# A change to a kernel

A Trainium2 kernel in raw Bass. Each change is traced through the code before it is run; then its result is given, and at the end why.

## The inputs

The reference program's inputs, by name, type and shape:

~~~text
L0_attn_x: float32 [8, 1024, 256]
L0_attn_Wq: float32 [256, 256]
L0_attn_bq: float32 [256]
L0_attn_Wk: float32 [256, 256]
L0_attn_bk: float32 [256]
L0_attn_Wv: float32 [256, 256]
L0_attn_bv: float32 [256]
L0_attn_gamma: float32 [1]
L0_ffn_gate_w: float32 [256, 8]
L0_ffn_gate_b: float32 [8]
L0_ffn_expert_w: float32 [8, 256, 256]
L0_ffn_expert_b: float32 [8, 256]
L1_attn_Wqkv: float32 [768, 256]
L1_attn_Wproj: float32 [256, 256]
L1_attn_bproj: float32 [256]
L1_ffn_w_router: float32 [256]
L1_ffn_w_block: float32 [256, 256]
~~~

## The kernel

This version passes the check below. Parts that the changes do not touch are left out, as marked.

~~~python
import concourse.bass as bass
from concourse import mybir
from contextlib import ExitStack
def build_two_layer_postln(nc, x, wqk_t, bqk, wv, bv, gamma, gate_w, gate_b, expert_w, expert_b,
                           wqkv_t, wproj_t, bproj, w_router, w_block, consts, out,
                           scratch_qkv, scratch_o):
    fp32 = mybir.dt.float32
    fp16 = mybir.dt.float16
    ALU = mybir.AluOpType
    ACT = mybir.ActivationFunctionType
    X = mybir.AxisListType.X
    NB, C, D = x.shape
    P = 128
    T = C // P
    TP = T // 2
# ... lines 16 to 25 left out
    HI, LO = 0, 1
# ... lines 27 to 37 left out
    with ctx:
        def sb(name, shape, dt=fp32):
            return ctx.enter_context(nc.sbuf_tensor(name, shape, dt))
        def sem(name):
# ... lines 42 to 54 stand in the diff
        prob = sb("prob", [P, 2, 512])
        scores = prob[:, :, :].rearrange("p a n -> p (a n)")
        gelu = sb("gelu", [P, 2, D])
        shared = sb("shared", [P, 6 * D])
        part = sb("part", [P, 4, D])
# ... lines 60 to 113 left out
        mres = sb("mres", [P, T])
# ... lines 115 to 144 left out
        xs_hi = sem("xs_hi")
        xs_lo = sem("xs_lo")
        a_full = sem("a_full")
        a_free = [sem(f"a_free{i}") for i in range(2)]
        b_full = sem("b_full")
# ... lines 150 to 180 left out
        wt_ready = sem("wt_ready")
# ... lines 182 to 188 stand in the diff
        stored = [sem(f"stored{i}") for i in range(3)]
# ... lines 190 to 208 left out
        out_stored = [sem(f"out_stored{p}") for p in range(TP)]
        waits_held = sem("waits_held")
# ... lines 211 to 224 left out
        def a_filled(a, name):
            return a * UA + a_use(name) + 1
        def b_uses(b):
            return b * UB - (len(LATE) if b == NB - 1 else 0)
        def b_filled(b, name):
            return b_uses(b) + b_use(name) + 1
# ... lines 231 to 244 left out
        def later(n):
            return not (isinstance(n, int) and n == 0)
        def a_ps(name):
            return a_bank[a_use(name) % 2][:, :]
        def b_ps(name):
            return b_bank[b_use(name) % 2][:, :]
# ... lines 251 to 255 left out
        def late_full(b, name):
            return a_full if moved(b, name) else b_full
# ... lines 258 to 263 left out
        def late_ps(b, name):
            return a_ps(in_a(name)) if moved(b, name) else b_ps(name)
# ... lines 266 to 297 left out
        def turned(home, hf):
# ... lines 299 to 310 stand in the diff
            o = P * (sum(T - 1 - n for n in range(j)) + i - j - 1)
# ... lines 312 to 318 left out
        x_d = x.rearrange("b (t p) d -> b p t d", p=P)
        out_d = out.rearrange("b (t p) d -> b p t d", p=P)
# ... lines 321 to 335 left out
        def _(sp):
# ... lines 337 to 348 stand in the diff
            load(const[:, :], consts, w_first)
# ... lines 350 to 365 left out
            def b_f(b, k):
                if k % 2 == 0:
                    return
                ft = k // 2
                sp.wait_ge(b_free[b_ring(f"F{k - 1}")], b_read(b, f"F{k - 1}"))
                sp.sem_inc(waits_held, 1)
                sp.wait_ge(b_free[b_ring(f"F{k}")], b_read(b, f"F{k}"))
                sp.sem_inc(waits_held, 1)
                sp.dma_start(scratch_qkv[P * ft:P * (ft + 1)], slots[SLOT[ft]]).then_inc(stored[SLOT[ft]], 16)
# ... lines 375 to 410 left out
            def b_loadv(b):
# ... lines 412 to 414 left out
                if b < NB - 1:
                    for hf in range(2):
                        sp.wait_ge(q_turned[hf], b + 1)
                        sp.sem_inc(waits_held, 1)
                for r in range(T):
                    sp.dma_start(home_rows(v_home(b), r), v_src[:, :, r, :]).then_inc(v_loaded, 16)
            def b_loado(b):
                sp.wait_ge(b_free[b_ring("O2")], b_read(b, "O2"))
                sp.sem_inc(waits_held, 1)
                sp.wait_ge(b_free[b_ring("O3")], b_read(b, "O3"))
                sp.sem_inc(waits_held, 1)
# ... lines 426 to 428 left out
                sp.sem_inc(waits_held, 1)
# ... lines 430 to 432 left out
                        .then_inc(o_loaded, 16)
# ... lines 434 to 451 stand in the diff
            turn(1, None, None)
# ... lines 453 to 464 left out
        def _(pool):
            for s in a_free + b_free + m_free:
                pool.sem_inc(s, 1)
# ... lines 468 to 481 left out
            def ln(n, k, side):
                pool.wait_ge((a_mv, b_mv)[side], 8 * n + k + 1)
                pool.sem_inc(waits_held, 1)
                pool.tensor_scalar(nm[side][:, k, :], mv[side][:, k, :, 0], -1.0, None, ALU.mult)
                pool.tensor_scalar(ve[side][:, k, :], mv[side][:, k, :, 1], EPS_LN, None, ALU.add)\
                    .then_inc(ve_sem[side], 1)
                pool.wait_ge(ve_sem[side], 8 * n + k + 1)
                pool.tensor_tensor(rs[side][:, k, :], ve[side][:, k, :], half[:, 0:2], ALU.pow)\
                    .then_inc(dev_sem[side], 1)
                pool.wait_ge(dev_sem[side], 8 * n + k + 1)
                pool.tensor_tensor(nm[side][:, k, :], nm[side][:, k, :], rs[side][:, k, :], ALU.mult)\
                    .then_inc((a_rs, b_rs)[side], 1)
# ... lines 494 to 500 stand in the diff
                pool.tensor_tensor(part[:, 0:2, :], part[:, 0:2, :], part[:, 2:4, :], ALU.add)\
                    .then_inc(part_sum, 1)
                pool.wait_ge(part_sum, 2 * T * a + 2 * t + 1)
                pool.tensor_tensor(part[:, 0, :], part[:, 0, :], part[:, 1, :], ALU.add)\
# ... lines 505 to 511 stand in the diff
                pool.sem_inc(waits_held, 1)
                pool.tensor_tensor(prod[:, 0, :], prod[:, 0, :], prod[:, 1, :], ALU.add).then_inc(t_sum, 1)
                pool.wait_ge(t_sum, 2 * a + 1)
                pool.wait_ge(t_row, a + 1)
                pool.tensor_tensor(prod[0:1, 0, :], prod[0:1, 0, :], prow, ALU.add).then_inc(t_sum, 1)
# ... lines 517 to 530 stand in the diff
                pool.tensor_copy(v_rows[hf].rearrange("p (s c) h -> p s c h", c=8),
                                 turned(v_home(b), hf)).then_inc(v_turned[hf], 1)
# ... lines 533 to 539 stand in the diff
                pool.wait_ge(p_rec, 4 * b + q + 1)
                pr = prob[:, q % 2, :].rearrange("p (a g) -> p a g", g=H)
                pool.tensor_tensor(pr, pr, srec[:, q % 2, :, None].broadcast_to([P, 32, H]), ALU.mult)\
                    .then_inc(p_ready, 1)
# ... lines 544 to 550 stand in the diff
                    a_sum(b, 0)
# ... lines 552 to 571 left out
                if c is not None:
# ... lines 573 to 575 left out
                    ln(c, 3, 1)
                if a is not None:
                    a_norm(a)
                if b is not None:
                    a_sum(b, 5)
# ... lines 581 to 617 stand in the diff
            def closing(b, c):
# ... lines 619 to 668 left out
        def _(act):
            def copy(dst, src, scale=1.0):
                return act.activation(dst, src, ACT.Copy, scale=scale)
            def bias_rows():
                act.wait_ge(w_first, 16 * N_FIRST)
                copy(bvr[:, :, :], small[:, 1, :, None].broadcast_to([P, KD, P])).then_inc(bvr_ready, 1)
            def split_hi(ns):
                act.wait_ge(w_loaded, 16 * N_LOADS)
                act.wait_ge(init_p, 3)
                for w, src, scale in SPLITS[ns]:
                    copy(w[:, HI, :, :], src, scale).then_inc(w_hi, 1)
                if ns.stop is None:
                    copy(bproj16[0:1, :], rowin[0:1, 0:D])
                    copy(gb16[0:1, :], rowin[0:1, D:D + E], WS)
                    copy(rowtmp[32:33, 0:D], rowin[32:33, 0:D])
                    copy(rowtmp[32:33, D:D + E], rowin[32:33, D:D + E], WS).then_inc(w_hi, 1)
            def a_xs(a, p):
                pair = slice(2 * p, 2 * p + 2)
# ... lines 687 to 693 stand in the diff
                    act.wait_ge(m_full, 32 * (a - 1) + 8 * (p + 1))
                copy(pair_cols(at, HI, p),
                     a_ps(name).rearrange("p (k n) -> p k n", k=KD)).then_inc(at_hi, 1)
            def a_gram(a, m):
                act.wait_ge(a_full, a_filled(a, f"GRAM{m}"))
                copy(gram[:, m, :], a_ps(f"GRAM{m}")[:, 0:D + 1]).then_inc(a_free[a_ring(f"GRAM{m}")], 1)
            def a_iq(a):
                act.wait_ge(a_full, a_filled(a, "IQCS"))
                copy(iq[:, :], a_ps("IQCS")[:, 0:D]).then_inc(iq_copied, 1)
            def a_m(a):
                act.wait_ge(m32_ready, a + 1)
                copy(m16[:, HI, :, :].rearrange("p k n -> p (k n)"), m32).then_inc(m_hi, 1)
            def a_cb(a):
                act.wait_ge(a_free[a_ring("CB")], a_read(a, "CB"))
                copy(c16[0:1, :], c32[0:1, :])
                copy(rowtmp[32:33, 0:D], c32[32:33, :]).then_inc(c_hi, 1)
# ... lines 710 to 715 left out
            def b_tx(b, p):
                act.wait_ge(b_full, b_filled(b, f"TX{p}"))
                copy(pair_cols(bt, HI, p),
                     b_ps(f"TX{p}").rearrange("p (k n) -> p k n", k=KD)).then_inc(bt_hi, 1)
            def b_f(b, k):
                act.wait_ge(b_full, b_filled(b, f"F{k}"))
                if k // 2 in (2, 4, 5):
                    act.wait_ge(*f_stored(b, (0, 1, 0, 0, 1, 2)[k // 2]))
                copy(f_part(k, HI), f_psum(k)).then_inc(f_hi, 1)
# ... lines 725 to 752 left out
            def b_tz(b, p):
                act.wait_ge(late_full(b, f"TZ{p}"), late_filled(b, f"TZ{p}"))
                copy(pair_cols(ct, HI, p),
                     late_ps(b, f"TZ{p}").rearrange("p (k n) -> p k n", k=KD)).then_inc(ct_hi, 1)
            def b_rout(b, h):
                act.wait_ge(late_full(b, f"ROUT{h}"), late_filled(b, f"ROUT{h}"))
                copy(scores[:, 512 * h:512 * (h + 1)], late_ps(b, f"ROUT{h}")).then_inc(late_free(b, f"ROUT{h}"), 1)
            def b_ff(b, p):
                act.wait_ge(ff_full, 4 * b + p + 1)
                act.wait_ge(ranked, b + 1)
                if p > 0:
                    act.wait_ge(gelu_used, 4 * b + p)
                act.activation(gelu[:, :, :].rearrange("p t n -> p (t n)"), m_bank[p][:, :],
                               ACT.Gelu_apprx_tanh, scale=1.0 / WS).then_inc(ff_read, 1)
            def normalise(dsts, srcs, k, side):
                for t in range(2):
                    ins = act.activation(dsts[t], srcs[t], ACT.Identity, bias=nm[side][:, k, t:t + 1],
                                         scale=rs[side][:, k, t:t + 1])
# ... lines 771 to 780 stand in the diff
                act.wait_ge(wt_ready, a + 1)
                if t == 0 and later(a):
                    act.wait_ge(*f_stored(a - 1, 3))
                for q in (2, 3):
                    act.wait_ge(m_full, 32 * a + 4 * t + q + 1)
                    if q == 2 and t >= 1:
                        act.wait_ge(moe_ready, T * a + t)
                    for h in range(2):
                        ins = copy(part[:, 2 * (q - 2) + h, :], m_bank[q][:, D * h:D * (h + 1)],
                                   wexp[:, t, 2 * q + h:2 * q + h + 1])
                    ins.then_inc(m_free[q], 1)
                act.wait_ge(m_free[3], T * a + t + 2)
# ... lines 793 to 811 stand in the diff
                if rs.start == 0:
                    act.wait_ge(q_turned[1], b + 1)
                for r in range(rs.start, rs.stop):
                    ins = copy(blockdiag[:, 1, :, DH * r:DH * (r + 1)], q_rows(b, 1), mask[:, r:r + 1])
# ... lines 816 to 823 left out
            def b_gelu(b, p):
# ... lines 825 to 830 stand in the diff
                act.wait_ge(q_loaded, 16 * T * (b + 1))
                copy(q_rows(b, hf).rearrange("p (s c) h -> p s c h", c=8),
                     turned(q_home(b), hf)).then_inc(q_turned[hf], 1)
            def turn(a, b, c):
# ... lines 835 to 916 left out
                if c is not None:
                    b_ff(c, 0)
                if a is not None:
                    a_cb(a)
                if b is not None:
# ... lines 922 to 990 stand in the diff
# ... lines 991 to 1093 left out
        def _(dve):
# ... lines 1095 to 1113 left out
            def pair_stats(srcs, n, k, side):
                if k > 0 or side == 0 and later(n):
                    dve.wait_ge((a_mv, b_mv)[side], 8 * n + k)
                for t in range(2):
                    ins = dve.bn_stats(stats[side][:, t, :], srcs[t])
                ins.then_inc(bn_done[side], 1)
                dve.wait_ge(bn_done[side], 8 * n + k + 1)
                dve.sem_inc(waits_held, 1)
                for t in range(2):
                    ins = dve.bn_aggr(mv[side][:, k, t, :], stats[side][:, t, :])
                ins.then_inc((a_mv, b_mv)[side], 1)
# ... lines 1125 to 1127 left out
            def a_tx(a, p):
                to_at_lo(a, f"TX{p}", p, p)
# ... lines 1130 to 1169 left out
            def a_m32(a):
                dve.wait_ge(a_full, a_filled(a, "M"))
# ... lines 1172 to 1180 left out
            def a_m16(a):
                dve.wait_ge(m_hi, a + 1)
                split_lo(m16[:, LO, :, :].rearrange("p k n -> p (k n)"), m32,
                         m16[:, HI, :, :].rearrange("p k n -> p (k n)")).then_inc(m_lo, 1)
# ... lines 1185 to 1190 stand in the diff
                dve.wait_ge(a_full, a_filled(a, f"AP{p}"))
                src = [a_ps(f"AP{p}")[:, D * t:D * (t + 1)] for t in range(2)]
                pair_stats(src, a, p, 0)
            def a_gate(a):
                dve.wait_ge(a_full, a_filled(a, "GATE"))
# ... lines 1196 to 1199 left out
                dve.tensor_tensor(gl[:, :, :], ps, bc(gs), ALU.subtract).then_inc(a_free[a_ring("GATE")], 1)
                dve.wait_ge(gexp, a + 1)
                dve.tensor_reduce(gs[:, :], ge[:, :, :], X, ALU.add).then_inc(v_step_a, 1)
# ... lines 1203 to 1211 left out
                dve.tensor_reduce(gs[:, :], gsel[:, 0, :, :], X, ALU.add).then_inc(v_step_a, 1)
                dve.wait_ge(v_step_a, done_a.next(a))
                dve.scalar_tensor_tensor(out=gr[:, :], in0=gs[:, :], scalar=0.0, in1=gs[:, :],
                                              op0=ALU.is_equal, op1=ALU.add).then_inc(v_step_a, 1)
# ... lines 1216 to 1218 left out
            def a_wt(a):
                dve.wait_ge(wt_hi, a + 1)
                split_lo(w16t[T * E:P, :], a_ps("WT")[T * E:P, 0:P], w16t[T * E:P, :]).then_inc(a_free[a_ring("WT")], 1)
# ... lines 1222 to 1224 left out
                    .then_inc(wt_ready, 1)
# ... lines 1226 to 1238 stand in the diff
                    q = e // 2
                    if e % 2 == 0:
                        dve.wait_ge(m_full, 32 * a + 4 * t + q + 1)
                    ins = dve.scalar_tensor_tensor(out=dst, in0=m_bank[q][:, D * (e % 2):D * (e % 2 + 1)],
# ... lines 1243 to 1251 left out
                dve.wait_ge(m_free[1], T * a + t + 2)
# ... lines 1253 to 1259 stand in the diff
            def b_f(b, k):
                dve.wait_ge(f_hi, 12 * b + k + 1)
                split_lo(f_part(k, LO), f_psum(k), f_part(k, HI)).then_inc(b_free[b_ring(f"F{k}")], 1)
            def spread(dst_half, rows, rs):
# ... lines 1264 to 1283 left out
            def b_s(b, q):
# ... lines 1285 to 1289 left out
                dve.tensor_tensor(pr, ps, smax[:, :, None].broadcast_to([P, 32, H]),
                                          ALU.subtract).then_inc(b_free[b_ring(f"S{q}")], 1)
            def b_ssum(b, q):
                pr = prob[:, q % 2, :].rearrange("p (a g) -> p a g", g=H)
                dve.wait_ge(p_exp, 4 * b + q + 1)
                dve.tensor_reduce(ssum[:, :], pr, X, ALU.add).then_inc(v_step_b, 1)
                dve.wait_ge(v_step_b, done_b.next(b))
                dve.reciprocal(srec[:, q % 2, :], ssum[:, :]).then_inc(p_rec, 1)
            def b_pt(b, q):
                dve.wait_ge(pt_hi, 4 * b + q + 1)
                split_lo(pt_part(q, LO), b_ps(f"PT{q}"), pt_part(q, HI)).then_inc(b_free[b_ring(f"PT{q}")], 1)
            def b_o(b, q):
                dve.wait_ge(o_hi, 4 * b + q + 1)
# ... lines 1303 to 1315 stand in the diff
                    .then_inc(late_free(b, f"TZ{p}"), 1)
            def b_scol(b, h):
                dve.wait_ge(late_full(b, f"SCOL{h}"), late_filled(b, f"SCOL{h}"))
                dve.tensor_copy(scol[:, 4 * h:4 * h + 4], late_ps(b, f"SCOL{h}")[:, 0:4])\
                    .then_inc(late_free(b, f"SCOL{h}"), 1)
            def b_rank(b, t):
                if t == 0:
                    dve.wait_ge(late_free(b, "SCOL0"), late_read(b, "SCOL0"))
                    dve.wait_ge(late_free(b, "SCOL1"), late_read(b, "SCOL1"))
                    dve.sem_inc(waits_held, 1)
                    dve.wait_ge(late_free(b, "ROUT1"), late_read(b, "ROUT1"))
                    if b == NB - 2:
                        dve.sem_inc(waits_held, 1)
# ... lines 1329 to 1338 left out
            def b_bound(b):
                dve.wait_ge(compared, T * (b + 1))
                dve.tensor_reduce(rank[:, :], rowsum[:, :, :], X, ALU.add).then_inc(v_step_b, 1)
                dve.wait_ge(v_step_b, done_b.next(b))
                dve.tensor_tensor(rank[:, :], rank[:, :], keep_less_after, ALU.add).then_inc(v_step_b, 1)
                dve.wait_ge(v_step_b, done_b.next(b))
            def b_select(b):
                for h in range(2):
                    cols = slice(4 * h, 4 * h + 4)
                    dve.wait_ge(late_full(b, f"RANK{h}"), late_filled(b, f"RANK{h}"))
                    dve.tensor_tensor(msel[:, cols], late_ps(b, f"RANK{h}")[:, 0:4], rank[:, cols], ALU.is_lt)\
                        .then_inc(late_free(b, f"RANK{h}"), 1)
                dve.wait_ge(late_free(b, "RANK0"), late_read(b, "RANK0"))
                dve.wait_ge(late_free(b, "RANK1"), late_read(b, "RANK1"))
# ... lines 1353 to 1359 stand in the diff
                    ins = dve.scalar_tensor_tensor(out=rows[t], in0=gelus[t],
                                                   scalar=msel[:, 2 * p + t:2 * p + t + 1], in1=rows[t],
                                                   op0=ALU.mult, op1=ALU.add)
                ins.then_inc(gelu_used, 1)
                dve.wait_ge(gelu_used, 4 * b + p + 1)
                pair_stats(rows, b, 4 + p, 1)
# ... lines 1366 to 1381 left out
            def turn(a, b, c):
# ... lines 1383 to 1462 left out
                if a is not None:
                    a_m32(a)
                    a_tx(a, 2)
# ... lines 1466 to 1527 stand in the diff
                    a_bias(a, 0)
# ... lines 1529 to 1621 left out
        def _(pe):
# ... lines 1623 to 1628 left out
            def transpose_pair(ps, src, p):
                for k in range(KD):
                    for t in range(2):
                        ins = pe.transpose(ps[:, 2 * P * k + P * t:2 * P * k + P * (t + 1)],
                                           src[:, 2 * p + t, P * k:P * (k + 1)], ident)
                return ins
            def tok(t):
                return slice(P * t, P * (t + 1))
            pe.wait_ge(init_p, 3)
# ... lines 1638 to 1644 stand in the diff
                cols = slice(P * m, P * (m + 1))
                sum_of(a_ps(f"GRAM{m}")[:, 0:D],
                       [(xs[:, t, i, cols], xs[:, t, j, :]) for t in range(T) for i, j in PASSES])
                sum_of(a_ps(f"GRAM{m}")[:, D:D + 1],
                       [(xs[:, t, i, cols], ones16[:, :]) for t in range(T) for i in (HI, LO)])\
                    .then_inc(a_full, 1)
            def a_t(a, m):
# ... lines 1652 to 1654 left out
                sum_of(a_ps(f"T{m}"), [(gram[:, k, P * m:P * (m + 1)], wqk[:, k, :]) for k in range(KD)])\
                    .then_inc(a_full, 1)
# ... lines 1657 to 1684 left out
            def a_m(a):
# ... lines 1686 to 1690 left out
                ins.then_inc(a_full, 1)
            def a_cb(a):
                pe.wait_ge(a_free[a_ring("CB")], a_before(a, "CB"))
                sum_of(a_ps("CB")[:, 0:D], [(bvr[:, k, :], g1[:, k, :]) for k in range(KD)])\
                    .then_inc(a_full, 1)
            def a_ap(a, p):
                pe.wait_ge(m_lo, a + 1)
                pe.wait_ge(c_lo, a + 1)
                pe.wait_ge(a_free[a_ring(f"AP{p}")], a_before(a, f"AP{p}"))
                for t in range(2):
                    ins = sum_of(a_ps(f"AP{p}")[:, D * t:D * (t + 1)],
                                 split_terms(lambda k, i: at[:, k, i, tok(2 * p + t)],
                                             lambda k, j: m16[:, j, k, :]) + [(rows16[:, :], c16[:, :])])
                ins.then_inc(a_full, 1)
# ... lines 1705 to 1711 stand in the diff
                for t in range(T):
                    ins = sum_of(a_ps("GATE")[:, E * t:E * (t + 1)],
                                 split_terms(lambda k, i: at[:, k, i, tok(t)],
                                             lambda k, j: gw[:, j, k, :]) + [(rows16[:, :], gb16[:, :])])
                ins.then_inc(a_full, 1)
            def a_wt(a):
                pe.wait_ge(sel_ready, a + 1)
                pe.wait_ge(a_free[a_ring("WT")], a_before(a, "WT"))
                pe.sem_inc(waits_held, 1)
                pe.transpose(a_ps("WT")[:, 0:P], gsel[:, :, :, :].rearrange("p l t e -> p (l t e)"), ident)\
                    .then_inc(a_full, 1)
            def a_bias(a, p):
# ... lines 1724 to 1729 left out
                ins.then_inc(a_full, 1)
            def a_moe(a, t, qs=range(4)):
                for q in qs:
                    if t == 0 and later(a):
                        pe.wait_ge(ff_read, 4 * (a - 1) + q + 1)
                    pe.wait_ge(m_free[q], T * a + t + 1)
                    sum_of(m_bank[q][:, :], split_terms(lambda k, i: at[:, k, i, tok(t)],
                                                        lambda k, j: we[:, j, k, 512 * q:512 * (q + 1)]))\
                        .then_inc(m_full, 1)
# ... lines 1739 to 1745 stand in the diff
                pe.wait_ge(b_free[1 - b_ring(f"F{k}")], b_other(b, f"F{k}", (f"TX{2 * hf}", f"TX{2 * hf + 1}")))
                sum_of(b_ps(f"F{k}"), split_terms(lambda k, i: wqkv[:, i, k, P * ft:P * (ft + 1)],
                                                  lambda k, j: bt[:, k, j, 512 * hf:512 * (hf + 1)]))\
                    .then_inc(b_full, 1)
# ... lines 1750 to 1771 left out
            def b_o(b, q):
# ... lines 1773 to 1781 left out
                ins.then_inc(b_full, 1)
            def b_pr(b, p):
# ... lines 1784 to 1792 left out
                ins.then_inc(b_full, 1)
# ... lines 1794 to 1800 stand in the diff
                    pe.wait_ge(late_free(b, f"TZ{p}"), late_read(b, f"TZ{p}"))
                sum_of(late_ps(b, f"ROUT{h}"), split_terms(lambda k, i: wrt[:, i, k, :],
                                                     lambda k, j: ct[:, k, j, 512 * h:512 * (h + 1)]))\
                    .then_inc(late_full(b, f"ROUT{h}"), 1)
            def b_scol(b, h):
                pe.wait_ge(late_free(b, f"SCOL{h}"), late_read(b, f"SCOL{h}") - 1)
                pe.wait_ge(late_free(b, f"ROUT{h}"), late_read(b, f"ROUT{h}"))
                pe.sem_inc(waits_held, 1)
# ... lines 1809 to 1811 left out
                ins.then_inc(late_full(b, f"SCOL{h}"), 1)
# ... lines 1813 to 1819 left out
            def b_ff(b, p):
                pe.wait_ge(late_free(b, f"TZ{p}"), late_read(b, f"TZ{p}"))
                if b == NB - 1:
                    pe.wait_ge(ff_read, 4 * b + p + 1)
                pe.wait_ge(m_free[p], T * (min(b + 2, NB) if isinstance(b, int) else b + 2) + 1)
                for t in range(2):
                    ins = sum_of(m_bank[p][:, D * t:D * (t + 1)],
                                 split_terms(lambda k, i: ct[:, k, i, tok(2 * p + t)],
                                             lambda k, j: wblk[:, j, k, :]))
                ins.then_inc(ff_full, 1)
            def turn(a, b, c):
# ... lines 1831 to 1911 left out
                if b is not None:
                    b_tx(b, 1)
                if a is not None:
                    a_ap(a, 0)
                if b is not None:
# ... lines 1917 to 1928 stand in the diff
                if a is not None:
                    a_ty(a, 0)
# ... lines 1931 to 1962 stand in the diff
                    a_bias(a, 2)
# ... lines 1964 to 2052 left out
    D, HEADS, DH = 256, 16, 16
# ... lines 2054 to 2089 left out
~~~

## The check

Each version is built for the chip and then run in the instruction-level simulator with its race detector on. The run must end, and the outputs must be finite and agree with the reference within bounds. A version can fail by a data race, a semaphore race, a deadlock, NaN or inf, wrong values, a read of memory that it has not written, or a refusal by the build. The simulator fills memory that was never written with NaN and refuses most reads of bytes that still belong to an earlier tile.

## Change 1, to the kernel above

~~~diff
--- before.py
+++ after.py
@@ -42,13 +42,10 @@
             return ctx.enter_context(nc.semaphore(name))
         blockdiag = sb("blockdiag", [P, 2, P, P], fp16)
         keys = sb("keys", [P, H, 2 * P], fp16)
-        x_in = sb("x_in", [P, T, D])
+        xb = [sb(f"xb{i}", [P, T, D]) for i in range(3)]
         xs = sb("xs", [P, T, 2, D], fp16)
         xs_words = xs[:, :, :, :].rearrange("p t l n -> p (t l n)").bitcast(fp32)
         at = sb("at", [P, KD, 2, C], fp16)
-        x1 = sb("x1", [P, T, D])
-        x2 = x1
-        x3 = sb("x3", [P, T, D])
         bt = sb("bt", [P, KD, 2, C], fp16)
         ct = sb("ct", [P, KD, 2, C], fp16)
         stage = sb("stage", [P, 2, 2 * C], fp16)
@@ -182,7 +179,6 @@
         wt_hi = sem("wt_hi")
         x1_ready = sem("x1_ready")
         x2_ready = sem("x2_ready")
-        x3_copied = sem("x3_copied")
         bt_hi = sem("bt_hi")
         ct_hi = sem("ct_hi")
         f_hi = sem("f_hi")
@@ -299,12 +295,12 @@
             return home.rearrange("p (h s c) -> p s c h", h=H, c=16)[:, :, 8 * hf:8 * hf + 8, :]
         def q_rows(b, hf):
             return q_last if b == NB - 1 and hf == 0 else q_turns[hf]
-        def x3_of(b):
-            return x1 if b == NB - 1 else x3
+        def x_of(b):
+            return xb[b % 3]
         def beats_on(b):
             return flat_we[:, 2 * C:] if b == NB - 2 else beats_keys
         def gelu_of(b, p):
-            return x_in[:, 2 * p:2 * p + 2, :] if b >= NB - 2 else gelu[:, :, :]
+            return x_of(NB)[:, 2 * p:2 * p + 2, :] if b >= NB - 2 else gelu[:, :, :]
         def beats(b, j, i):
             if i == j:
                 return beats_in[:, P * i:P * (i + 1)]
@@ -337,12 +333,10 @@
             def load(dst, src, loaded=w_loaded):
                 sp.dma_start(dst, src).then_inc(loaded, 16)
             def load_x(a, p):
-                if later(a):
-                    sp.wait_ge(xs_lo, 4 * (a - 1) + p + 1)
+                if a >= 3:
+                    sp.wait_ge(out_stored[p], 16 * (a - 2))
                     sp.sem_inc(waits_held, 1)
-                    sp.wait_ge(a_full, a_filled(a - 1, f"TX{p}"))
-                    sp.sem_inc(waits_held, 1)
-                sp.dma_start(x_in[:, 2 * p:2 * p + 2, :], x_d[a][:, 2 * p:2 * p + 2, :])\
+                sp.dma_start(x_of(a)[:, 2 * p:2 * p + 2, :], x_d[a][:, 2 * p:2 * p + 2, :])\
                     .then_inc(x_ready[p], 16)
             for p in range(TP):
                 load_x(0, p)
@@ -434,18 +428,27 @@
             def turn(a, b, c):
                 if c is not None:
                     b_loado(c)
-                if a is not None:
+                if c is None:
                     for p in range(TP):
                         load_x(a, p)
                 if b == NB - 1:
                     b_loads(b)
                 elif b is not None:
+                    more = a is not None and c is not None
                     b_f(b, 1)
                     b_f(b, 3)
                     b_f(b, 5)
+                    if more:
+                        load_x(a, 0)
                     b_loadq(b)
+                    if more:
+                        load_x(a, 1)
                     b_f(b, 7)
+                    if more:
+                        load_x(a, 2)
                     b_f(b, 9)
+                    if more:
+                        load_x(a, 3)
                     b_f(b, 11)
                     b_loadk(b)
                     b_loadv(b)
@@ -494,7 +497,7 @@
             def a_xs(a, p):
                 pair = slice(2 * p, 2 * p + 2)
                 pool.wait_ge(xs_hi, 4 * a + p + 1)
-                pool.tensor_tensor(xs[:, pair, LO, :], x_in[:, pair, :], xs[:, pair, HI, :], ALU.subtract)\
+                pool.tensor_tensor(xs[:, pair, LO, :], x_of(a)[:, pair, :], xs[:, pair, HI, :], ALU.subtract)\
                     .then_inc(xs_lo, 1)
             def a_sum(a, t):
                 pool.wait_ge(parted, T * a + t + 1)
@@ -505,7 +508,7 @@
                     .then_inc(part_sum, 1)
                 pool.wait_ge(part_sum, 2 * T * a + 2 * t + 2)
                 pool.wait_ge(chained, T * a + t + 1)
-                pool.tensor_tensor(x1[:, t, :], x1[:, t, :], part[:, 0, :], ALU.add)\
+                pool.tensor_tensor(x_of(a)[:, t, :], x_of(a)[:, t, :], part[:, 0, :], ALU.add)\
                     .then_inc(moe_ready, 1)
             def a_tsum(a):
                 pool.wait_ge(t_prod, 2 * a + 2)
@@ -517,14 +520,6 @@
             def a_norm(a):
                 pool.wait_ge(a_free[a_ring("NORM")], a_read(a, "NORM"))
                 pool.tensor_tensor(inv[:, :], nrm[:, :], half[:, 0:4], ALU.pow).then_inc(inv_ready, 1)
-            def b_copy(b, p):
-                pool.wait_ge(x2_ready, 4 * b + p + 1)
-                pool.sem_inc(waits_held, 1)
-                if later(b):
-                    pool.wait_ge(out_stored[p], 16 * b)
-                    pool.sem_inc(waits_held, 1)
-                pool.tensor_copy(x3[:, 2 * p:2 * p + 2, :], x2[:, 2 * p:2 * p + 2, :])\
-                    .then_inc(x3_copied, 1)
             def b_turnv(b, hf):
                 pool.wait_ge(v_loaded, 16 * T * (b + 1))
                 pool.sem_inc(waits_held, 1)
@@ -533,7 +528,7 @@
             def b_res(b, p):
                 pool.wait_ge(ranked, b + 1)
                 pool.sem_inc(waits_held, 1)
-                pair = x3[:, 2 * p:2 * p + 2, :]
+                pair = x_of(b)[:, 2 * p:2 * p + 2, :]
                 pool.tensor_tensor(pair, pair, mres[:, 2 * p:2 * p + 2, None].broadcast_to([P, 2, D]), ALU.mult)\
                     .then_inc(x3_scaled, 1)
             def b_s(b, q):
@@ -544,7 +539,7 @@
             def b_store(b, p):
                 pool.wait_ge(y_ready, 4 * b + p + 1)
                 pool.sem_inc(waits_held, 1)
-                pool.dma_start(out_d[b][:, 2 * p:2 * p + 2, :], x3_of(b)[:, 2 * p:2 * p + 2, :])\
+                pool.dma_start(out_d[b][:, 2 * p:2 * p + 2, :], x_of(b)[:, 2 * p:2 * p + 2, :])\
                     .then_inc(out_stored[p], 16)
             def turn(a, b, c):
                 if b is not None:
@@ -581,37 +576,28 @@
                     ln(b, 6, 0)
                     a_sum(b, 6)
                     a_sum(b, 7)
+                if b is not None:
+                    ln(b, 7, 0)
                 if c is not None:
                     ln(c, 4, 1)
-                if b is not None:
-                    ln(b, 7, 0)
-                if c is not None:
+                if a is not None:
+                    ln(a, 0, 0)
+                if c is not None:
+                    b_store(c, 0)
                     ln(c, 5, 1)
-                    b_store(c, 0)
-                if a is not None:
-                    ln(a, 0, 0)
+                if a is not None:
+                    ln(a, 1, 0)
                 if c is not None:
                     b_store(c, 1)
-                if b is not None:
-                    b_copy(b, 0)
-                if a is not None:
-                    ln(a, 1, 0)
-                if c is not None:
                     ln(c, 6, 1)
-                if b is not None:
-                    b_copy(b, 1)
-                if c is not None:
                     ln(c, 7, 1)
                     b_store(c, 2)
+                if a is not None:
+                    ln(a, 2, 0)
+                    ln(a, 3, 0)
+                if c is not None:
                     b_store(c, 3)
-                if b is not None:
-                    b_copy(b, 2)
-                if a is not None:
-                    ln(a, 2, 0)
-                if b is not None:
-                    b_copy(b, 3)
-                if a is not None:
-                    ln(a, 3, 0)
+                if a is not None:
                     if a + 1 < NB:
                         for p in range(TP):
                             a_xs(a + 1, p)
@@ -687,7 +673,7 @@
                 act.wait_ge(x_ready[p], 16 * (a + 1))
                 if later(a):
                     act.wait_ge(a_full, a_filled(a - 1, "AP3"))
-                copy(xs[:, pair, HI, :], x_in[:, pair, :]).then_inc(xs_hi, 1)
+                copy(xs[:, pair, HI, :], x_of(a)[:, pair, :]).then_inc(xs_hi, 1)
             def to_at_hi(a, name, p, n):
                 act.wait_ge(a_full, a_filled(a, name))
                 if n < 4 and later(a):
@@ -771,10 +757,7 @@
                 return ins
             def a_apn(a, p):
                 act.wait_ge(a_rs, 8 * a + p + 1)
-                if later(a):
-                    act.wait_ge(b_full, b_filled(a - 1, f"TX{p}"))
-                    act.wait_ge(x3_copied, 4 * (a - 1) + p + 1)
-                normalise([x1[:, 2 * p + t, :] for t in range(2)],
+                normalise([x_of(a)[:, 2 * p + t, :] for t in range(2)],
                           [a_ps(f"AP{p}")[:, D * t:D * (t + 1)] for t in range(2)], p, 0)\
                     .then_inc(a_free[a_ring(f"AP{p}")], 1)
             def a_moe(a, t):
@@ -793,19 +776,19 @@
                 act.sem_inc(parted, 1)
             def a_ln2n(a, p):
                 act.wait_ge(a_rs, 8 * a + 4 + p + 1)
-                rows = [x2[:, 2 * p + t, :] for t in range(2)]
+                rows = [x_of(a)[:, 2 * p + t, :] for t in range(2)]
                 normalise(rows, rows, 4 + p, 0).then_inc(x2_ready, 1)
             def b_prn(b, p):
-                rows = [x3_of(b)[:, 2 * p + t, :] for t in range(2)]
+                rows = [x_of(b)[:, 2 * p + t, :] for t in range(2)]
                 act.wait_ge(b_rs, 8 * b + p + 1)
                 normalise(rows, rows, p, 1).then_inc(x3_ready, 1)
             def b_res(b, p):
                 act.wait_ge(ranked, b + 1)
                 for t in range(2):
-                    ins = copy(x3_of(b)[:, 2 * p + t, :], x3_of(b)[:, 2 * p + t, :], mres[:, 2 * p + t:2 * p + t + 1])
+                    ins = copy(x_of(b)[:, 2 * p + t, :], x_of(b)[:, 2 * p + t, :], mres[:, 2 * p + t:2 * p + t + 1])
                 ins.then_inc(x3_scaled, 1)
             def b_ffn(b, p):
-                rows = [x3_of(b)[:, 2 * p + t, :] for t in range(2)]
+                rows = [x_of(b)[:, 2 * p + t, :] for t in range(2)]
                 act.wait_ge(b_rs, 8 * b + 4 + p + 1)
                 normalise(rows, rows, 4 + p, 1).then_inc(y_ready, 1)
             def b_spreadq(b, rs, last=T // 2):
@@ -825,6 +808,8 @@
                 act.wait_ge(ff_full, 4 * b + p + 1)
                 if b == NB - 1:
                     act.wait_ge(gelu_used, 4 * (b - 1) + p + 1)
+                else:
+                    act.wait_ge(out_stored[p], 16 * (NB - 2))
                 act.activation(gelu_of(b, p).rearrange("p t n -> p (t n)"), m_bank[p][:, :],
                                ACT.Gelu_apprx_tanh, scale=1.0 / WS).then_inc(ff_read, 1)
             def b_turnq(b, hf):
@@ -922,69 +907,71 @@
                     b_tx(b, 0)
                 if a is not None:
                     to_at_hi(a, "TX3", 3, 3)
+                if b is not None:
+                    b_tx(b, 1)
+                    a_ln2n(b, 3)
                 if c is not None:
                     b_res(c, 1)
+                if b is not None:
+                    b_tx(b, 2)
+                    b_tx(b, 3)
+                if c is not None:
                     b_ff(c, 1)
                 if b is not None:
-                    b_tx(b, 1)
-                if c is not None:
+                    b_f(b, 0)
+                if c is not None:
+                    b_ffn(c, 0)
                     b_res(c, 2)
                     b_res(c, 3)
-                if c is not None:
-                    b_ffn(c, 0)
-                if b is not None:
-                    b_tx(b, 2)
-                    a_ln2n(b, 3)
+                if b is not None:
+                    b_f(b, 1)
+                if a is not None:
+                    a_apn(a, 0)
+                if b is not None:
+                    b_f(b, 2)
+                if c is not None:
+                    b_ff(c, 2)
+                if b is not None:
+                    b_f(b, 3)
                 if c is not None:
                     b_ffn(c, 1)
-                if b is not None:
-                    b_tx(b, 3)
-                if c is not None:
-                    b_ff(c, 2)
-                if b is not None:
-                    b_f(b, 0)
-                    b_f(b, 1)
+                if a is not None:
+                    to_at_hi(a, "TY0", 0, 4)
+                if b is not None:
+                    b_f(b, 4)
                 if c is not None:
                     b_ff(c, 3)
-                if a is not None:
-                    a_apn(a, 0)
-                if b is not None:
-                    b_f(b, 2)
+                if b is not None:
+                    b_f(b, 5)
+                if a is not None:
+                    a_apn(a, 1)
+                if b is not None:
+                    b_f(b, 6)
+                if a is not None:
+                    to_at_hi(a, "TY1", 1, 5)
                 if c is not None:
                     b_ffn(c, 2)
                 if b is not None:
-                    b_f(b, 3)
-                if a is not None:
-                    to_at_hi(a, "TY0", 0, 4)
-                    a_apn(a, 1)
-                if b is not None:
-                    b_f(b, 4)
+                    b_f(b, 7)
+                if a is not None:
+                    a_apn(a, 2)
+                if b is not None:
+                    b_f(b, 8)
                 if c is not None:
                     b_ffn(c, 3)
                 if b is not None:
-                    b_f(b, 5)
-                if a is not None:
-                    to_at_hi(a, "TY1", 1, 5)
-                if b is not None:
-                    b_f(b, 6)
-                if a is not None:
-                    a_apn(a, 2)
-                if b is not None:
-                    b_f(b, 7)
-                    b_f(b, 8)
+                    b_f(b, 9)
                 if a is not None:
                     to_at_hi(a, "TY2", 2, 6)
                     a_apn(a, 3)
                 if b is not None:
-                    b_f(b, 9)
+                    b_f(b, 10)
                 if a is not None:
                     to_at_hi(a, "TY3", 3, 7)
                 if b is not None:
-                    b_f(b, 10)
+                    b_f(b, 11)
                 if a is not None:
                     a_gate(a)
-                if b is not None:
-                    b_f(b, 11)
                 if a is not None:
                     if a + 1 < NB:
                         for p in range(TP - 1):
@@ -1185,6 +1172,7 @@
             def a_cb(a):
                 dve.wait_ge(a_full, a_filled(a, "CB"))
                 dve.tensor_tensor(c32[:, :], a_ps("CB")[:, 0:D], gt[:, :], ALU.mult).then_inc(a_free[a_ring("CB")], 1)
+            def a_cb_lo(a):
                 dve.wait_ge(c_hi, a + 1)
                 split_lo(c16[32:33, :], c32[32:33, :], rowtmp[32:33, 0:D]).then_inc(c_lo, 1)
             def a_ap(a, p):
@@ -1226,13 +1214,13 @@
             def a_bias(a, p):
                 dve.wait_ge(a_full, a_filled(a, f"BIAS{p}"))
                 for t in range(2):
-                    row = x1[:, 2 * p + t, :]
+                    row = x_of(a)[:, 2 * p + t, :]
                     ins = dve.scalar_tensor_tensor(out=row, in0=a_ps(f"BIAS{p}")[:, D * t:D * (t + 1)],
                                                    scalar=gs[:, 2 * p + t:2 * p + t + 1], in1=row,
                                                    op0=ALU.mult, op1=ALU.add)
                 ins.then_inc(a_free[a_ring(f"BIAS{p}")], 1)
             def a_moe(a, t):
-                dst = x1[:, t, :]
+                dst = x_of(a)[:, t, :]
                 if t % 2 == 0:
                     dve.wait_ge(a_free[a_ring(f"BIAS{t // 2}")], a_read(a, f"BIAS{t // 2}"))
                 for e in range(4):
@@ -1253,7 +1241,7 @@
                 dve.sem_inc(chained, 1)
             def a_ln2(a, p):
                 dve.wait_ge(moe_ready, T * a + 2 * p + 2)
-                pair_stats([x1[:, 2 * p + t, :] for t in range(2)], a, 4 + p, 0)
+                pair_stats([x_of(a)[:, 2 * p + t, :] for t in range(2)], a, 4 + p, 0)
             def b_tx(b, p):
                 dve.wait_ge(bt_hi, 4 * b + p + 1)
                 transposed_lo(pair_cols(bt, LO, p), b_ps(f"TX{p}"), pair_cols(bt, HI, p)).then_inc(b_free[b_ring(f"TX{p}")], 1)
@@ -1303,13 +1291,11 @@
                 split_lo(o_part(q, LO), o_psum(q), o_part(q, HI)).then_inc(b_free[b_ring(f"O{q}")], 1)
             def b_pr(b, p):
                 dve.wait_ge(b_full, b_filled(b, f"PR{p}"))
-                if b < NB - 1:
-                    dve.wait_ge(x3_copied, 4 * b + p + 1)
-                pair = x3_of(b)[:, 2 * p:2 * p + 2, :]
+                pair = x_of(b)[:, 2 * p:2 * p + 2, :]
                 dve.tensor_tensor(pair, b_ps(f"PR{p}").rearrange("p (t n) -> p t n", t=2),
                                           pair, ALU.add).then_inc(b_free[b_ring(f"PR{p}")], 1)
                 dve.wait_ge(b_free[b_ring(f"PR{p}")], b_read(b, f"PR{p}"))
-                pair_stats([x3_of(b)[:, 2 * p + t, :] for t in range(2)], b, p, 1)
+                pair_stats([x_of(b)[:, 2 * p + t, :] for t in range(2)], b, p, 1)
             def b_tz(b, p):
                 dve.wait_ge(ct_hi, 4 * b + p + 1)
                 transposed_lo(pair_cols(ct, LO, p), late_ps(b, f"TZ{p}"), pair_cols(ct, HI, p))\
@@ -1353,7 +1339,7 @@
                 dve.tensor_scalar(mres[:, :], msel[:, :], -1.0, 2.0, ALU.mult, ALU.add).then_inc(ranked, 1)
             def b_ff(b, p):
                 gelus = [gelu_of(b, p)[:, t, :] for t in range(2)]
-                rows = [x3_of(b)[:, 2 * p + t, :] for t in range(2)]
+                rows = [x_of(b)[:, 2 * p + t, :] for t in range(2)]
                 dve.wait_ge(x3_scaled, 4 * b + p + 1)
                 dve.wait_ge(ff_read, 4 * (b + 1) + p + 1)
                 for t in range(2):
@@ -1466,62 +1452,63 @@
                     a_m16(a)
                     a_cb(a)
                 if b is not None:
+                    a_ln2(b, 3)
+                if a is not None:
+                    a_cb_lo(a)
+                if b is not None:
                     b_tx(b, 0)
+                if a is not None:
+                    a_tx(a, 3)
+                if b is not None:
+                    b_tx(b, 1)
                 if c is not None:
                     b_ff(c, 0)
-                if b is not None:
-                    a_ln2(b, 3)
-                if a is not None:
-                    a_tx(a, 3)
+                if a is not None:
+                    a_ap(a, 0)
+                if b is not None:
+                    b_tx(b, 2)
+                    b_tx(b, 3)
+                    b_f(b, 0)
                 if c is not None:
                     b_ff(c, 1)
-                if b is not None:
-                    b_tx(b, 1)
-                if a is not None:
-                    a_ap(a, 0)
-                if b is not None:
-                    b_tx(b, 2)
                 if a is not None:
                     a_ap(a, 1)
                 if b is not None:
-                    b_tx(b, 3)
+                    b_f(b, 1)
+                    b_f(b, 2)
                 if c is not None:
                     b_ff(c, 2)
                 if b is not None:
-                    b_f(b, 0)
-                    b_f(b, 1)
-                if c is not None:
-                    b_ff(c, 3)
-                if b is not None:
-                    b_f(b, 2)
                     b_f(b, 3)
                 if a is not None:
                     to_at_lo(a, "TY0", 0, 4)
                 if b is not None:
                     b_f(b, 4)
                     b_f(b, 5)
+                if c is not None:
+                    b_ff(c, 3)
+                if b is not None:
+                    b_f(b, 6)
                 if a is not None:
                     to_at_lo(a, "TY1", 1, 5)
                     a_ap(a, 2)
                 if b is not None:
-                    b_f(b, 6)
+                    b_f(b, 7)
                 if a is not None:
                     a_ap(a, 3)
                 if b is not None:
-                    b_f(b, 7)
                     b_f(b, 8)
+                    b_f(b, 9)
                 if a is not None:
                     to_at_lo(a, "TY2", 2, 6)
                 if b is not None:
-                    b_f(b, 9)
+                    b_f(b, 10)
                 if a is not None:
                     to_at_lo(a, "TY3", 3, 7)
                 if b is not None:
-                    b_f(b, 10)
+                    b_f(b, 11)
                 if a is not None:
                     a_gate(a)
-                if b is not None:
-                    b_f(b, 11)
                 if a is not None:
                     a_wt(a)
                     a_wexp(a)
@@ -1638,7 +1625,7 @@
             def a_tx(a, p):
                 pe.wait_ge(x_ready[p], 16 * (a + 1))
                 pe.wait_ge(a_free[a_ring(f"TX{p}")], a_before(a, f"TX{p}"))
-                transpose_pair(a_ps(f"TX{p}"), x_in, p).then_inc(a_full, 1)
+                transpose_pair(a_ps(f"TX{p}"), x_of(a), p).then_inc(a_full, 1)
             def a_gram(a, m):
                 pe.wait_ge(xs_lo, 4 * (a + 1))
                 pe.wait_ge(a_free[a_ring(f"GRAM{m}")], a_before(a, f"GRAM{m}"))
@@ -1705,7 +1692,7 @@
             def a_ty(a, p):
                 pe.wait_ge(a_free[a_ring(f"TY{p}")], a_before(a, f"TY{p}"))
                 pe.wait_ge(a_free[1 - a_ring(f"TY{p}")], a_other(a, f"TY{p}", (f"AP{p}",)))
-                transpose_pair(a_ps(f"TY{p}"), x1, p).then_inc(a_full, 1)
+                transpose_pair(a_ps(f"TY{p}"), x_of(a), p).then_inc(a_full, 1)
             def a_gate(a):
                 pe.wait_ge(a_free[a_ring("GATE")], a_before(a, "GATE"))
                 pe.wait_ge(a_free[1 - a_ring("GATE")], a_other(a, "GATE", [f"TY{p}" for p in range(TP)]))
@@ -1739,7 +1726,7 @@
             def b_tx(b, p):
                 pe.wait_ge(x2_ready, 4 * b + p + 1)
                 pe.wait_ge(b_free[b_ring(f"TX{p}")], b_before(b, f"TX{p}"))
-                transpose_pair(b_ps(f"TX{p}"), x2, p).then_inc(b_full, 1)
+                transpose_pair(b_ps(f"TX{p}"), x_of(b), p).then_inc(b_full, 1)
             def b_f(b, k):
                 ft, hf = k // 2, k % 2
                 pe.wait_ge(b_free[b_ring(f"F{k}")], b_before(b, f"F{k}"))
@@ -1794,7 +1781,7 @@
             def b_tz(b, p):
                 pe.wait_ge(x3_ready, 4 * b + p + 1)
                 pe.wait_ge(late_free(b, f"TZ{p}"), late_read(b, f"TZ{p}") - 1)
-                transpose_pair(late_ps(b, f"TZ{p}"), x3_of(b), p).then_inc(late_full(b, f"TZ{p}"), 1)
+                transpose_pair(late_ps(b, f"TZ{p}"), x_of(b), p).then_inc(late_full(b, f"TZ{p}"), 1)
             def b_rout(b, h):
                 pe.wait_ge(late_free(b, f"ROUT{h}"), late_read(b, f"ROUT{h}") - 1)
                 for p in (2 * h, 2 * h + 1):
@@ -1917,12 +1904,14 @@
                     b_tx(b, 2)
                 if c is not None:
                     b_ff(c, 2)
-                    b_ff(c, 3)
-                if a is not None:
-                    a_ap(a, 1)
                 if b is not None:
                     b_tx(b, 3)
                     b_f(b, 0)
+                if c is not None:
+                    b_ff(c, 3)
+                if a is not None:
+                    a_ap(a, 1)
+                if b is not None:
                     b_f(b, 1)
                     b_f(b, 2)
                     b_f(b, 3)
@@ -1931,32 +1920,30 @@
                 if b is not None:
                     b_f(b, 4)
                     b_f(b, 5)
+                    b_f(b, 6)
                 if a is not None:
                     a_ty(a, 1)
                     a_ap(a, 2)
                 if b is not None:
-                    b_f(b, 6)
+                    b_f(b, 7)
                 if a is not None:
                     a_ap(a, 3)
                 if b is not None:
-                    b_f(b, 7)
                     b_f(b, 8)
+                    b_f(b, 9)
                 if a is not None:
                     a_ty(a, 2)
                 if b is not None:
-                    b_f(b, 9)
+                    b_f(b, 10)
                 if a is not None:
                     a_ty(a, 3)
                 if b is not None:
-                    b_f(b, 10)
+                    b_f(b, 11)
                 if a is not None:
                     a_gate(a)
-                if b is not None:
-                    b_f(b, 11)
-                if a is not None:
-                    a_moe(a, 0, (0,))
+                    a_moe(a, 0, (0, 1))
                     a_wt(a)
-                    a_moe(a, 0, (1, 2))
+                    a_moe(a, 0, (2,))
                     a_bias(a, 0)
                     a_bias(a, 1)
                     a_moe(a, 0, (3,))
~~~

### Trace

1. Hunks in order.
- Buffers: `x_in`, `x1`/`x2` and `x3` become `xb[0..2]`, each [P, T, D]. `x3_copied` goes. `x_of(b)` is `xb[b % 3]`, and the late gelu lands in `x_of(NB)`.
- SP: `load_x` loses its `xs_lo` and `a_full` waits and gains `out_stored[p]` for a >= 3. `turn` places the loads at new points.
- Pool: `b_copy` goes; the `ln` and `b_store` calls are reordered.
- ScalarE: `a_apn` loses two waits, the late gelu gains one, and the turn is reordered.
- VectorE: `a_cb` is split into `a_cb` and `a_cb_lo`; `b_pr` loses `x3_copied`; the turn is reordered.
- TensorE: source names change, the F calls move, and moe q=1 moves before `a_wt`.

2. Space. There were three [P, T, D] fp32 tensors (`x_in`, `x1`, `x3`), since `x2 = x1` is an alias. There are three now, so growth is zero.

3. Can raw x be overwritten while still read? `a_apn(a, p)` now writes the rows that `a_xs` and `a_tx` read. PE `a_gram` waits `xs_lo` >= 4(a+1), so all Pool reads are done. AP comes after GRAM and after TX on the `a_full` count. VectorE waits `a_filled(a, "AP{p}")`, Pool `ln` raises `a_rs`, and `a_apn` waits `a_rs` >= 8a+p+1. ScalarE's own `xs_hi` copies feed `xs_lo`. This chain covers all three readers.

4. Can `b_pr` overwrite x2 before its transpose reads it? It waits `b_full` for PR{p}, which follows TX{p} on PE's in-order matmul stream, and PE waited `x2_ready` before TX. That replaces the copy. The waits removed from `a_apn(a)` protected batch a-1's rows, which now sit in a different buffer.

5. Can load a hit batch a-3? For a=3 it waits `out_stored[p]` >= 16, for a=4 it waits 32, and for a=NB-1 it waits 16(NB-3). Each is the store of batch a-3, whose pair p goes out after the last writer, `b_ffn`. Earlier PE readers (`b_tz`) precede `ranked`. This reuse is closed.

6. Late gelu: `xb[NB % 3]` last held batch NB-3. The new wait is `out_stored[p]` >= 16*(NB-2), which is the stores of batches 0..NB-3. For b=NB-1 the wait on `gelu_used` remains. The bytes are free.

7. Do stores of one pair overlap on `out_stored[p]`, now that Pool no longer waits? Store(0,p) must meet SP's wait of 16 before load 3 is issued. Load 3 raises `x_ready[p]`, ScalarE reads it in `a_xs(3, p)`, and store(1,p) comes in the following turn. In the tail, store(NB-2,p) needs the gelu that waited 16*(NB-2). Ordered up to store(NB-2,p); after that only the total, 16*NB, is waited for.

8. Is there a cycle in the reordered turn? Take a=2, b=1, c=0.
- SP: F1, F3, F5, load(3,0), loadq, load(3,1), F7, load(3,2), F9, load(3,3), F11. Load(3,0) needs store(0,0), hence `y_ready` from `b_ffn(0,0)`, hence `ln(0,4,1)` after VectorE `b_ff(0,0)`.
- Pool has `ln(a,0,0)` before that store. It needs VectorE `a_ap(a,0)`, directly after `b_ff(c,0)`.
- ScalarE reaches `b_ffn(c,0)` after F0; PE issues F0 after `b_ff(c,2)` and TX3, neither of which needs SP's later loads.
- ScalarE F4 needs F part 0 stored, F8 part 1, and F10 part 2; all three stores precede load(3,0) on SP. `a_moe` needs part 3, whose store follows load(3,1), which needs `b_ffn(c,1)`, placed after F3.
- `ln(a,1,0)` comes after store(c,0) and before `a_apn(a,1)`. Store(c,2) needs `b_ffn(c,2)`, which ScalarE has before `a_apn(a,2)`. `ln(a,3,0)` precedes store(c,3).
No cycle shows in the printed lines.

9. The CB split: `c_lo` is still raised after `c_hi` >= a+1. Between the halves VectorE runs `a_ln2(b,3)`, which waits for `moe_ready` of the earlier batch. ScalarE's `a_cb` is independent of it. Moe q=1 early keeps the order 0,1,2,3 on `m_full`, so its counts hold.

10. Now the first loads, where `a >= 3` is false. SP runs `load_x(0, p)` for all p, then constant and weight loads, then `turn(1, None, None)`. There c is None, so `load_x(1, p)` is issued with no wait. The numbering (SP's a is one ahead) makes the next turn (2, 0, None); c is again None and `load_x(2, p)` comes before any `b_f` wait. All three do `.then_inc(x_ready[p], 16)` on the same semaphore.

11. Who separates these increments? The old lines did: load 1 waited `xs_lo` >= p+1, and that subtraction followed `xs_hi`, which followed `x_ready[p]` >= 16. Load 2 waited `xs_lo` >= 4+p+1. The consumers are unchanged: ScalarE waits `x_ready[p]` >= 16*(a+1), and so does PE `a_tx`.

12. Run by hand with p=0. Load 0 will give 16 increments, one per SDMA engine, and load 1 another 16. The Trainium skill's DMA page states that engines finish independently and that two DMAs in flight sharing a semaphore let an early finisher of the later one fill the count. If engines 0 to 7 finish both loads while 8 to 15 have finished neither, the value is 16. `x_ready[0] >= 16` passes with half of batch 0 missing. At 32, loads 1 and 2 mix likewise. Different buffers do not help: the wait protects `xb[0]`, but increments for `xb[1]` can meet it.

13. Could issue order on SP close this? The same page says completion is not FIFO per issuing engine, so it cannot. The left-out SP lines between the first load and `turn`, and after `turn(1, None, None)`, might hold a wait. None is printed, and the removed waits stood inside `load_x`. From a=3 on, the `out_stored` chain passes through consumers of load 2, so only the start is exposed.

14. Weighing. Buffer reuse, the late gelu and the engine orders hold on the printed lines. The ungated loads 0, 1 and 2 on each `x_ready[p]` let a wait be met by different increments, and this is reached at the first wait of batch 0. The stale read that could follow is its consequence on some schedules, while the ambiguous wait exists on every one. The forecast is a semaphore race on `x_ready`.

Verdict before the run: it fails with a semaphore race (chance of passing: 17 in 100).

### Result

The version failed with a semaphore race.

~~~text
SemaphoreRace: SP (I-89) increments semaphore 106:x_ready0 from 16 to 32 and is not ordered after Activation (I-2677)'s wait for it >= 16, which can be met by SP (I-52) (incremented it to 16) and also by this update: on hardware the wait may pass after either.
~~~

## Trying a fix

Steps 10 to 12 found this: SP I-52 is load 0 (`x_ready0` to 16), SP I-89 is load 1 (16 to 32), and I-2677 is ScalarE's wait in `a_xs(0, 0)`. While the loads share `x_ready[p]` and the consumers' waits stay at 16*(a+1), the repair must order each load's increments after the previous load's sixteen; SP itself can wait for those.

~~~diff
--- before.py
+++ after.py
@@ -334,4 +334,7 @@
                 sp.dma_start(dst, src).then_inc(loaded, 16)
             def load_x(a, p):
+                if later(a):
+                    sp.wait_ge(x_ready[p], 16 * a)
+                    sp.sem_inc(waits_held, 1)
                 if a >= 3:
                     sp.wait_ge(out_stored[p], 16 * (a - 2))
~~~

Before load a, SP now sees all 16 * a increments, so the new ones follow every increment that ScalarE's and PE's waits for earlier batches count. The wait needs only a DMA already issued, so it adds no cycle, semaphore or buffer. `out_stored[p]` is separated up to store(NB-2,p) by the chain of step 7. The remaining risk is a second fault hidden behind the first, in the reordered turns, the buffer reuse or left-out lines. Chance of passing: 77 in 100.

The patched version passed the check.

The pass confirms that the added wait closes the reported race and that no second fault shows; the patched version was not run on a chip. It is a cure: load a is issued only after load a-1 of that pair has landed. The overlap of those two loads is given up. From a = 3 on, the new wait repeats what the `out_stored` chain already orders. The SP lines between the calls for loads 0 and 1 are left out, but the message shows that nothing in them orders load 1's increments after ScalarE's wait.

## Why change 1 failed

A wait for at least a count is unambiguous when any increment that it does not count is ordered after the wait, or after the increments that it does count. The Trainium skill's DMA page gives the reason: up to 16 engines finish independently, so increments of a second load in flight can complete the 16.

Before the change, the `xs_lo` wait stood behind ScalarE's wait and the `a_full` wait behind PE's.

By that page a chip could be harmed too: ScalarE or PE could read partly landed x. Not run.

The trace in hindsight. The forecast was right, and by the real cause. Steps 10 to 12 decided it. Step 11 traces only the `xs_lo` half of the old protection; the `a_full` half, which covers PE, appears in step 1 alone. Step 10's turn (2, 0, None) and step 13's missing gate rested on left-out lines. The result settles the gate for loads 0 and 1; the pass of the patched version supports steps 3 to 9 in the simulator only.

To carry over. When new buffers make a load's reuse waits look unnecessary, check whether those waits also kept the next DMA on the same semaphore behind every consumer's wait for the previous count; if so, keep that order, make the issuing engine wait for the previous count itself, or give each load in flight its own semaphore.
